# A change to a kernel

A Trainium2 kernel in raw Bass. Each change is traced through the code before it is run; then its result is given, and at the end why.

## The inputs

From the reference program:

~~~python
kernel_name = 'mk_lm_tower_d4_tok_ids256_r4_7a4506'
~~~

The reference program's inputs, by name, type and shape:

~~~text
x: int32 [64, 256]
itok_BS_0_255: int32 [64, 256]
itok_BS_0_511: int32 [64, 256]
itok_BS_0_127: int32 [64, 256]
itok_BS_0_63: int32 [64, 256]
itok_BS_0_3: int32 [64, 256]
L0_tok_E_et: float32 [64, 16]
L0_tok_E_fc: float32 [64, 16]
L0_tok_E_sc: float32 [128, 16]
L0_tok_E_of: float32 [128, 16]
L0_tok_E_tt: float32 [64, 16]
L0_tok_E_rc: float32 [4, 16]
L0_tok_W: float32 [64, 96]
L0_tok_b: float32 [64]
L0_tok_gamma: float32 [64]
L0_tok_beta: float32 [64]
L0_attn_Wq: float32 [64, 64]
L0_attn_Wk: float32 [64, 64]
L0_ffn_gamma: float32 [64]
L0_ffn_beta: float32 [64]
L0_ffn_Wr: float32 [64, 8]
L0_ffn_br: float32 [8]
L0_ffn_W1: float32 [8, 64, 128]
L0_ffn_b1: float32 [8, 128]
L0_ffn_W2: float32 [8, 128, 64]
L0_ffn_b2: float32 [8, 64]
L1_attn_w_qkv: float32 [64, 192]
L1_attn_b_qkv: float32 [192]
L1_attn_w_proj: float32 [64, 64]
L1_attn_b_proj: float32 [64]
L1_ffn_Wr: float32 [64, 8]
L1_ffn_br: float32 [8]
L1_ffn_W1: float32 [8, 64, 128]
L1_ffn_b1: float32 [8, 128]
L1_ffn_W2: float32 [8, 128, 64]
L1_ffn_b2: float32 [8, 64]
L1_ffn_gamma: float32 [64]
L1_ffn_beta: float32 [64]
L2_attn_WQ: float32 [64, 512]
L2_attn_WK: float32 [64, 512]
L2_attn_WV: float32 [64, 512]
L2_attn_Wout: float32 [512, 64]
L2_attn_bout: float32 [64]
L2_ffn_W_gat: float32 [64, 16]
L2_ffn_att_src: float32 [4, 4]
L2_ffn_att_dst: float32 [4, 4]
L2_ffn_b_gat: float32 [16]
L2_ffn_ln_gamma: float32 [16]
L2_ffn_ln_beta: float32 [16]
L2_ffn_W1: float32 [4, 64, 128]
L2_ffn_b1: float32 [4, 128]
L2_ffn_W2: float32 [4, 128, 64]
L2_ffn_b2: float32 [4, 64]
L2_ffn_edge_index: int32 [2, 262144]
L3_attn_w_qkv: float32 [64, 192]
L3_attn_w_proj: float32 [64, 64]
L3_attn_b_proj: float32 [64]
L3_attn_slopes: float32 [8]
L3_ffn_gate_w: float32 [64, 16]
L3_ffn_gate_b: float32 [16]
L3_ffn_w1: float32 [16, 64, 128]
L3_ffn_w2: float32 [16, 64, 128]
L3_ffn_w3: float32 [16, 128, 64]
~~~

## The kernel

This version passes the check below. Parts that the changes do not touch are left out, as marked.

~~~python
from contextlib import ExitStack
import concourse.bass as bass
from concourse import mybir
F32 = mybir.dt.float32
BF16 = mybir.dt.bfloat16
I32 = mybir.dt.int32
ACT = mybir.ActivationFunctionType
ALU = mybir.AluOpType
AX = mybir.AxisListType
ds = bass.ds
P = 128
D = 64
B, S = 64, 256
TOKENS = B * S
TILES = TOKENS // P
TPB = S // P
BIG = 1e30
def bc(ap, axis, n):
    shape = list(ap.shape)
    shape.insert(axis, n)
    return ap.unsqueeze(axis).broadcast_to(shape)
# ... lines 22 to 24 left out
def chain(eng, sem, i=0, per=0, base=0):
    n = [0]
    def link(ins):
        n[0] += 1
        ins.then_inc(sem, 1)
        eng.wait_ge(sem, base + i * per + n[0])
    link.count = n
    return link
class Stage:
    def __init__(self, nc, name):
        self.nc, self.name = nc, name
# ... lines 36 to 39 left out
    def sb(self, name, shape, dt=F32):
        return self.ctx.enter_context(self.nc.sbuf_tensor(f"{self.name}_{name}", shape, dt))
    def ps(self, name, shape, dt=F32):
        return self.ctx.enter_context(self.nc.psum_tensor(f"{self.name}_{name}", shape, dt))
    def sem(self, name):
        s = self.nc.alloc_semaphore(f"{self.name}_{name}")
        self.sems.append(s)
        return s
# ... lines 48 to 70 left out
def embed(nc, g, ids, tables, W, b):
# ... lines 72 to 77 left out
    NI = TILES // 4
# ... lines 79 to 82 left out
    with Stage(nc, "embed") as st:
# ... lines 84 to 103 left out
        cleared, loaded, own = st.sem("cleared"), st.sem("loaded"), st.sem("vec_own")
# ... lines 105 to 112 left out
        with nc.Block() as block:
# ... lines 114 to 153 left out
            def _(v):
# ... lines 155 to 161 left out
                vec.tensor_reduce(tot[:], w[:], AX.X, ALU.add, apply_absolute_value=True).then_inc(abs_sum, 1)
# ... lines 163 to 188 left out
                def collect(i):
                    v.wait_ge(z_full, i + 1)
                    to = g.H[:, 4 * i:4 * i + 4, :].rearrange("p (b t) d -> p b t d", b=2)
                    vec.tensor_reduce(to, sums(i % 2), AX.X, ALU.add).then_inc(z_read, 1)
# ... lines 193 to 204 left out
                v.wait_ge(z_read, NI)
            @block.tensor
            def _(pe):
# ... lines 208 to 221 left out
                def spread_ids(i):
                    pe.wait_ge(ids_cast, i // (NI // CASTS) + 1)
# ... lines 224 to 244 left out
def layernorm(nc, g, name, src, gamma=None, beta=None, keep=None, transposed=False, add=None, packed=False, doubled=False, constant=False, edges=None, drained=None, room=None):
    HT = 16
    NI = TILES // (2 * HT)
    N2 = D // 2
    with Stage(nc, name) as st:
# ... lines 250 to 256 left out
        params, own = st.sem("params"), st.sem("vec_own")
        var_ready, std_ready = st.sem("var_ready"), st.sem("std_ready")
        normed, turned, evacuated, kept = (st.sem(n) for n in ("normed", "turned", "evacuated", "kept"))
        copies = keep is not None and transposed
        doubled_in = st.sem("doubled_in")
        with nc.Block() as block:
            if doubled:
                @block.sync
                def _(sp):
                    for c in range(2 * NI):
                        sp.wait_ge(evacuated, 4 + 2 * (c + 1))
                        s = slice(c * HT * P, (c + 1) * HT * P)
                        sp.dma_start(g.XT[D:P, s], g.XT[0:D, s]).then_inc(doubled_in, 16)
                    sp.wait_ge(doubled_in, 16 * 2 * NI)
            if gamma is not None:
                @block.sync
                def _(sp):
# ... lines 274 to 277 left out
                    if drained is not None:
                        sp.wait_ge(*drained)
            @block.vector
            def _(v):
# ... lines 282 to 286 left out
                even, odd = stats[:, :, 1], stats[:, :, 4]
# ... lines 288 to 308 left out
                with v.Fori(0, NI) as i:
                    for n, step in enumerate(steps):
                        last = n == len(steps) - 1
                        for k in range(2):
                            s = ds((i * 2 + k) * HT, HT)
                            if n == 0:
                                if transposed:
                                    v.wait_ge(turned, 2 * i + k + 1)
                                if copies:
                                    v.wait_ge(kept, 2 * i + k + 1)
                            else:
                                v.wait_ge(own, base + i * 2 * (len(steps) - 1) + 2 * (n - 1) + k + 1)
                            to = to_keep[:, s, :] if last and to_keep is not None else xn[:, k]
                            m = step(to, src[:, s, :] if n == 0 else xn[:, k], s)
                            m.then_inc(normed if last else own, 1)
# ... lines 324 to 326 left out
            def _(act):
                act.wait_ge(var_ready, 1)
                nc.scalar.activation(std[:], var[:], ACT.Sqrt, bias=g.eps[:], scale=1.0 / D).then_inc(std_ready, 1)
                if transposed:
                    act.sem_inc(evacuated, 4)
                    if copies:
                        act.sem_inc(kept, 2)
                    with act.Fori(0, NI) as i:
                        for k in range(2):
                            if copies:
                                act.wait_ge(normed, 2 * i + k + 1)
                                nc.scalar.copy(keep[:, ds((i * 2 + k) * HT, HT), :], xn[:, k]).then_inc(kept, 1)
                            act.wait_ge(turned, 2 * i + k + 3)
                            if packed:
                                nc.scalar.copy(g.XT[:, ds((i * 2 + k) * (HT // 2) * P, HT // 2 * P)], pt[k][:]).then_inc(evacuated, 2)
                                continue
                            xt = g.XT[0:D, ds((i * 2 + k) * HT * P, HT * P)].rearrange("d (m two q) -> d m two q", two=2, q=P)
                            for odd in range(2):
                                nc.scalar.copy(xt[:, :, odd, :], pt[k][D * odd:D * odd + D, :].rearrange("d (m q) -> d m q", q=P)).then_inc(evacuated, 1)
            if transposed:
                @block.tensor
                def _(pe):
                    pe.sem_inc(turned, 2)
                    with pe.Fori(0, NI) as i:
                        for k in range(2):
                            pe.wait_ge(normed, 2 * i + k + 1)
                            pe.wait_ge(evacuated, 4 * i + 2 * k + 2)
                            for m in range(HT // 2):
# ... lines 355 to 361 stand in the diff
    if known:
        QT, BY_ACT, BY_POOL, BY_DVE = TILES, (1, 5), (3, 7), (0, 2, 4, 6)
        ORDER, OUT_DVE = (0, 3, 2, 1, 4, 7, 6, 5), (4, 7, 6)
    else:
        QT, BY_ACT, BY_POOL, BY_DVE = 2 * HT, (0, 2), (1, 3, 4), (5, 6, 7)
        ORDER, OUT_DVE = (0, 1, 2, 3, 4, 5, 6, 7), (5, 6)
    QUARTERS = TILES // QT
    OUT_ACT = tuple(n for n in ORDER if n not in OUT_DVE)
    ones = doubled or constant
    with Stage(nc, name) as st:
        if keep is None:
# ... lines 373 to 375 left out
        if again is not None:
            gb = st.sb("gb", [P, 2])
        pt = [st.ps(f"pt{k}", [P, HT // 2 * P]) for k in range(BUFS)]
        params, own, ones_made, pool_own = (st.sem(n) for n in ("params", "vec_own", "ones_made", "pool_own"))
# ... lines 380 to 382 left out
        first = 1 if ones else 0
        def place(n):
            if keep is not None:
                return keep[:, n * HT:(n + 1) * HT, :]
            for base, mine in ((0, BY_ACT), (2, BY_POOL), (4, BY_DVE)):
                if n in mine:
                    return xn[:, base + mine.index(n) % 2]
        def room_free(eng, n, mine):
            at = mine.index(n)
            if keep is None and at >= 2:
                eng.wait_ge(turned, ORDER.index(mine[at - 2]) + 1)
        def scale_known(eng, n):
            eng.wait_ge(scaled, n * HT // QT + 1)
        def out(eng, n, op, done):
            eng.wait_ge(turned, ORDER.index(n) + 1)
            p = pt[ORDER.index(n) % BUFS]
            if doubled:
                xt = g.XT[0:D, n * HT * P:(n + 1) * HT * P].rearrange("d (m two q) -> d m two q", two=2, q=P)
                for odd in range(2):
                    m = op(xt[:, :, odd, :], p[D * odd:D * odd + D, :].rearrange("d (m q) -> d m q", q=P))
            else:
                m = op(g.XT[:, n * (HT // 2) * P:(n + 1) * (HT // 2) * P], p[:])
            m.then_inc(done, 1)
# ... lines 406 to 411 stand in the diff
                            sp.dma_start(gb[half * D:half * D + D, n:n + 1], v.unsqueeze(1)).then_inc(params, 16)
                if doubled:
                    for n in ORDER:
                        if n in OUT_ACT:
                            sp.wait_ge(out_a, OUT_ACT.index(n) + 1)
                        else:
                            sp.wait_ge(out_v, OUT_DVE.index(n) + 1)
                        s = slice(n * HT * P, (n + 1) * HT * P)
                        sp.dma_start(g.XT[D:P, s], g.XT[0:D, s]).then_inc(doubled_in, 16)
# ... lines 421 to 426 stand in the diff
                    s = slice(n * HT, (n + 1) * HT)
                    scale_known(pool, n)
                    room_free(pool, n, BY_POOL)
                    to = place(n)[:, :, first:]
                    nc.gpsimd.tensor_tensor(to, src[:, s, first:], bc(mean[:, s], 2, D - first), ALU.subtract).then_inc(pool_own, 1)
                    pool.wait_ge(pool_own, at + 1)
                    nc.gpsimd.tensor_tensor(to, to, bc(rstd[:, s], 2, D - first), ALU.mult).then_inc(normed_p, 1)
            @block.vector
            def _(v):
                vec = nc.vector
                link = chain(v, own)
                def gather(q, part):
                    for t in range(q * QT + part * HT, q * QT + (part + 1) * HT):
                        m = vec.bn_stats(stats[:, t, :], src[:, t, :])
                    return m
                def moments(q):
                    s = slice(q * QT, (q + 1) * QT)
                    even, odd = stats[:, s, 1], stats[:, s, 4]
                    vec.tensor_tensor(mean[:, s], even, odd, ALU.add)
                    vec.tensor_tensor(var[:, s], stats[:, s, 2], stats[:, s, 5], ALU.add)
                    link(vec.tensor_tensor(gap[:, s], even, odd, ALU.subtract))
# ... lines 448 to 464 left out
                def norm(n):
# ... lines 466 to 469 left out
                    vec.tensor_tensor(to, to, bc(rstd[:, s], 2, D - first), ALU.mult).then_inc(normed_v, 1)
# ... lines 471 to 541 left out
            def _(pe):
                if ones:
                    pe.wait_ge(ones_made, 1)
                for at, n in enumerate(ORDER):
                    for done, mine in ((normed_a, BY_ACT), (normed_p, BY_POOL), (normed_v, BY_DVE)):
                        if n in mine:
                            pe.wait_ge(done, mine.index(n) + 1)
                    if at >= BUFS:
                        free = ORDER[at - BUFS]
                        if free in OUT_ACT:
                            pe.wait_ge(out_a, OUT_ACT.index(free) + 1)
                        else:
                            pe.wait_ge(out_v, OUT_DVE.index(free) + 1)
# ... lines 555 to 591 left out
def route(nc, g, name, Wr, br, E, ahead, probs=False):
    with Stage(nc, name) as st:
# ... lines 594 to 597 left out
        PAIRS = TILES // 2
        parts_n = max(1, PAIRS * E // 512)
        step = PAIRS // parts_n
        pl = st.ps("logits", [P, 2, PAIRS, E])
        loaded, own, part_full = st.sem("loaded"), st.sem("vec_own"), st.sem("part_full")
# ... lines 603 to 660 left out
class GateSplit:
    def __init__(self, nc, g, st, E, scratch):
        self.nc, self.g, self.E = nc, g, E
        self.g3 = g.GT[:, TOKENS // 2:].rearrange("p (t c) -> p t c", c=D)
        self.rest = scratch
        self.pt = [st.ps(f"gt{k}", [P, 8 * P], BF16) for k in range(2)]
        self.split, self.turned, self.moved, self.zeroed = (
            st.sem(n) for n in ("gates_split", "gates_turned", "gates_moved", "gates_zeroed"))
    def gpsimd(self):
        self.nc.gpsimd.memset(self.g.GT[:, TOKENS // 2:].bitcast(F32), 0.0).then_inc(self.zeroed, 1)
    def vector(self, eng, link, G):
        v, E = self.nc.vector, self.E
        hi, mid, lo = (self.g3[:, :, n * E:(n + 1) * E] for n in range(3))
        eng.wait_ge(self.zeroed, 1)
        link(v.tensor_copy(hi, G))
        link(v.tensor_tensor(self.rest, G, hi, ALU.subtract))
        link(v.tensor_copy(mid, self.rest))
        link(v.tensor_tensor(self.rest, self.rest, mid, ALU.subtract))
        v.tensor_copy(lo, self.rest).then_inc(self.split, 1)
# ... lines 680 to 718 left out
class ExpertTables:
    def __init__(self, nc, st, W1, W2, b1=None, b2=None, Wg=None):
        E, _, F = W1.shape
        self.nc, self.E, self.F, self.gated = nc, E, F, Wg is not None
        self.sources = W1, W2, b1, b2, Wg
        self.w1 = st.sb("w", [P, E, F])
        self.wg = st.sb("wg", [P, E, F]) if self.gated else None
        self.w2 = st.sb("w2", [F, E, D])
        self.b1s, self.b2f = (None, None) if self.gated else (st.sb("b1", [F, E]), st.sb("b2f", [P, D]))
        self.pick = st.sb("pick", [P, E, P], BF16)
        self.loaded, self.cleared, self.picked = st.sem("loaded"), st.sem("cleared"), st.sem("picked")
        self.LOADS = 5 if self.gated else 10
    def sync(self, sp):
        W1, W2, b1, b2, Wg = self.sources
        E, halves, loaded = self.E, (slice(0, D), slice(D, P)), self.loaded
        for half in halves:
            sp.dma_start(self.w1[half], W1.rearrange("e d f -> d e f")).then_inc(loaded, 16)
        if self.gated:
            for half in halves:
                sp.dma_start(self.wg[half], Wg.rearrange("e d f -> d e f")).then_inc(loaded, 16)
        sp.dma_start(self.w2[:], W2.rearrange("e f d -> f e d")).then_inc(loaded, 16)
        if not self.gated:
            with self.nc.allow_non_contiguous_dma(reason="small bias, turned"):
                sp.dma_start(self.b1s[:], b1.rearrange("e f -> f e")).then_inc(loaded, 16)
            sp.wait_ge(self.cleared, 2)
            for base in (0, D):
                for n in range(3):
                    sp.dma_start(self.b2f[base + n * E:base + (n + 1) * E, :], b2).then_inc(loaded, 16)
    def gpsimd(self, pool):
        pick = self.pick
        self.nc.gpsimd.memset(pick[:].rearrange("p e q -> p (e q)").bitcast(F32), 0.0).then_inc(self.cleared, 1)
        if not self.gated:
            self.nc.gpsimd.memset(self.b2f[:], 0.0).then_inc(self.cleared, 1)
        pool.wait_ge(self.cleared, 1 if self.gated else 2)
        done = 0
        for base in (0, D):
            for n in range(3):
                self.nc.gpsimd.affine_select(out=pick[:], in_=pick[:], compare_op=ALU.not_equal, fill=1.0, base=-base - n * self.E,
                                             pattern=[[-1, self.E], [0, P]], channel_multiplier=1).then_inc(self.picked, 1)
                done += 1
                pool.wait_ge(self.picked, done)
def experts(nc, g, name, tables, target=None, hide=0, measure=False):
# ... lines 761 to 766 left out
    loaded, picked = tables.loaded, tables.picked
    halves = [slice(0, D), slice(D, P)]
    with Stage(nc, name) as st:
# ... lines 770 to 775 left out
        hp = [st.ps(f"hp{s}", [F, 2, U]) for s in range(SLOTS)]
# ... lines 777 to 780 left out
        own = st.sem("vec_own")
# ... lines 782 to 784 left out
        with nc.Block() as block:
# ... lines 786 to 790 left out
            def _(pe):
# ... lines 792 to 800 left out
                def first(u):
# ... lines 802 to 915 left out
def allocate(nc, ctx):
    g = Shared()
    def sb(name, shape, dt=F32):
        return ctx.enter_context(nc.sbuf_tensor(name, shape, dt))
    g.H = sb("H", [P, TILES, D])
    g.X = sb("X", [P, TILES, D])
    g.XT = sb("XT", [P, TOKENS])
    g.GT = sb("GT", [P, TOKENS], BF16)
# ... lines 924 to 939 left out
def attn0(nc, g, I):
    scale = D ** -0.5
    halves = [slice(0, D), slice(D, P)]
    W = D + 1
    with Stage(nc, "attx") as kept:
# ... lines 945 to 947 left out
        with Stage(nc, "atta") as st:
# ... lines 949 to 965 left out
            with nc.Block() as block:
# ... lines 967 to 1027 left out
                def _(act):
                    def exps(b):
                        act.wait_ge(max_ready, b + 1)
                        if b >= 2:
                            act.wait_ge(turned, b - 1)
                        for q in range(TPB):
                            m = nc.scalar.activation(prob[:, b % 2, q, :].rearrange("p (a k) -> p a k", a=TPB), score_region(b)[:, :, q, :],
                                                     ACT.Exp, bias=nm[:, b % 2, q:q + 1], scale=scale)
                        m.then_inc(prob_ready, 1)
# ... lines 1037 to 1081 left out
def attn2(nc, g, q, I):
# ... lines 1083 to 1088 left out
    with Stage(nc, "attc") as st:
        room = g.X[0:D].rearrange("p t d -> p (t d)").rearrange("p (n c) -> p n c", c=HEADS * D)
        W = {w: room[:, n, :] for n, w in enumerate(("WQ", "WK", "WV"))}
# ... lines 1092 to 1122 left out
        with nc.Block() as block:
# ... lines 1124 to 1257 left out
            def _(act):
# ... lines 1259 to 1262 left out
                def exps(b, hp):
                    act.wait_ge(max_ready, 4 * b + hp + 1)
                    if 4 * b + hp >= 2:
                        act.wait_ge(totaled, 4 * b + hp - 1)
                    for n in range(2):
                        for a in range(TPB):
                            m = nc.scalar.activation(prob[:, hp % 2, n, a, :], sc[(0, 1, 1, 0)[hp]][:, n, a * S:(a + 1) * S], ACT.Exp,
                                                     bias=nm[:, b % 2, n, hp, a:a + 1], scale=scale)
                    m.then_inc(summed, 1)
# ... lines 1272 to 1371 left out
def attn1(nc, g, I):
    turned_norm(nc, g, "ln_attb", g.H, constant=True)
    HEADS, DH, NEIGHBOURS = 8, 8, 31
    SETS, GROUPS, ROWS = 2, 4, 32
# ... lines 1376 to 1381 left out
    with Stage(nc, "attb") as st:
# ... lines 1383 to 1410 left out
        with nc.Block() as block:
# ... lines 1412 to 1536 left out
            def _(act):
                def exps(b):
                    act.wait_ge(st_full, b + 1)
                    if b:
                        act.wait_ge(o_full, b)
                    nc.scalar.activation(g.X[:, 0:TILES // 4, :].rearrange("p t d -> p (t d)"), r2[:].rearrange("p c n -> p (c n)"), ACT.Exp,
                                         scale=scale).then_inc(prob_ready, 1)
# ... lines 1544 to 1619 left out
def attn3(nc, g, I):
    turned_norm(nc, g, "ln_attd", g.H, known=True)
    HEADS, DH = 8, 8
    SETS, GROUPS, ROWS = 2, 4, 32
# ... lines 1624 to 1845 left out
def route_sequences(nc, g, name, Wr, br, E, ahead):
    capacity = float(-(-TOKENS * 5 // (4 * E)))
    with Stage(nc, name) as st:
# ... lines 1849 to 1857 left out
        loaded, own = st.sem("loaded"), st.sem("vec_own")
# ... lines 1859 to 1928 left out
EDGES = 262144
# ... lines 1930 to 1935 left out
class EdgeOrder:
    def __init__(self, nc, g, q, st):
# ... lines 1938 to 1943 left out
        self.index = st.sb("index", [P, TILES], I32)
        self.stepped, self.loaded, self.signs_own = st.sem("stepped"), st.sem("edges_in"), st.sem("signs_own")
        self.swapped = [st.sem(f"swapped{h}") for h in range(2)]
        self.gathered = [st.sem(f"gathered{k}") for k in range(2)]
# ... lines 1948 to 1987 left out
        vec = self.nc.vector
        link = chain(v, self.signs_own)
# ... lines 1990 to 1997 left out
    def vector(self, v):
        vec, n = self.nc.vector, self.at["vector"]
        self.at["vector"] += 1
        kind, k, b, part, parity, *swaps = self.slots[n]
        src, to, other = self.bufs[parity], self.bufs[1 - parity], self.other
# ... lines 2003 to 2028 left out
        else:
            d = k - self.row_bits
            first = b == d - 1
# ... lines 2032 to 2039 left out
    def sync(self, sp):
        n = self.at["sync"]
        self.at["sync"] += 1
        kind, k, b, part, parity = self.slots[n][0:5]
        d = k - self.row_bits
        if kind == "merge" and b > 0:
            result, bit = parity, b - 1
        elif kind == "within" and b == 0 and self.row_bits <= k < EDGES.bit_length() - 1:
            result, bit = 1 - parity, k - self.row_bits
        else:
            return
        cols = slice(part * (ROW // 2), (part + 1) * (ROW // 2))
        sp.wait_ge(self.stepped, n + 1)
        for mine, theirs in self.partners(bit):
            sp.dma_start(self.other[mine, cols], self.bufs[result][theirs, cols]).then_inc(self.swapped[part], 16)
# ... lines 2055 to 2058 left out
    def search(self, pool):
        gp, g = self.nc.gpsimd, self.g
        C = 16
# ... lines 2062 to 2065 left out
        places = [flat[:, 9 * 512 + n * C * wide:9 * 512 + (n + 1) * C * wide] for n in range(2)]
# ... lines 2067 to 2070 left out
        def look(table, width, turn, counts):
            rooms = [x[:, 0:C * width].rearrange("p (c w) -> p c w", w=width) for x in places]
            def fetch(n):
                for c in range(n * C, (n + 1) * C):
                    gp.indirect_dma_start(out=rooms[n % 2][:, c - n * C, :], out_offset=None, in_=table,
                                          in_offset=bass.IndirectOffsetOnAxis(ap=self.index[:, c:c + 1], axis=0)
                                          ).then_inc(self.gathered[n % 2], 16)
            fetch(0)
            for n in range(chunks):
# ... lines 2080 to 2082 left out
                pool.wait_ge(self.gathered[n % 2], 16 * C * (turn * chunks // 2 + n // 2 + 1))
# ... lines 2084 to 2104 left out
HEADS2, CH = 4, 16
TAB = CH + HEADS2
ST = 2 * HEADS2 + CH
class Gat:
    def __init__(self, nc, g, ctx):
        def sb(name, shape, dt=F32):
            return ctx.enter_context(nc.sbuf_tensor("gat_" + name, shape, dt))
        flat = g.X[:].rearrange("p t d -> p (t d)")
        self.keys, self.dst, self.src_row, self.keep = (flat[:, n * ROW:(n + 1) * ROW] for n in range(4))
        self.start_row, self.end_row = (sb(n, [P, TILES], I32) for n in ("start_row", "end_row"))
        self.first_row = sb("first_row", [P, 1], I32)
        self.first_end = sb("first_end", [P, 1], I32)
        self.t_table = nc.dram_tensor("gat_node_table", [TOKENS, TAB], F32).ap()
        self.t_dst = nc.dram_tensor("gat_dst_table", [TOKENS, HEADS2], F32).ap()
        self.t_starts = nc.dram_tensor("gat_starts", [EDGES + TOKENS, HEADS2], F32).ap()
        self.t_state = nc.dram_tensor("gat_states", [EDGES + 1, ST], F32).ap()
        self.t_carry = nc.dram_tensor("gat_carries", [P, ST], F32).ap()
        self.t_end = nc.dram_tensor("gat_end_rows", [TOKENS, 1], I32).ap()
        self.t_edge_dst = nc.dram_tensor("gat_row_ends", [2, P], I32).ap()
        self.t_place = nc.dram_tensor("gat_places", [HOT_COLUMNS, P], F32).ap()
        self.t_keys = nc.dram_tensor("gat_keys", [P, ROW], F32).ap()
        self.t_samples = nc.dram_tensor("gat_samples", [P, SAMPLES], F32).ap()
        self.t_blocks = nc.dram_tensor("gat_blocks", [P * SAMPLES, ROW // SAMPLES], F32).ap()
    def lows(self, g):
        return g.XT[:, TOKENS - HOT_COLUMNS:TOKENS]
    def tables(self, nc, ctx):
        self.table = ctx.enter_context(nc.sbuf_tensor("gat_table", [P, TILES, TAB], F32))
        self.a_dst = ctx.enter_context(nc.sbuf_tensor("gat_a_dst", [P, TILES, HEADS2], F32))
# ... lines 2133 to 2136 left out
def lane_of_nodes(nc, g, q, order):
    with Stage(nc, "ends") as st:
# ... lines 2139 to 2145 left out
        made, own, floats, sampled, hot_ready, counted, copied, summed = (
            st.sem(n) for n in ("made", "vec_own", "floats", "sampled", "hot_ready", "counted", "copied", "summed"))
        keys, dst, spare = order.sorted_keys(), order.other.bitcast(I32), order.spare()
        with nc.Block() as block:
# ... lines 2150 to 2173 left out
            def _(v):
# ... lines 2175 to 2197 left out
                vec.tensor_copy(order.index[:], order.lane[:]).then_inc(order.lanes_ready, 1)
def locate_runs(nc, g, q, order):
    with Stage(nc, "runs") as st:
# ... lines 2201 to 2204 left out
        own, shift_ready, shifted, ends_ready, ends_out = (
            st.sem(n) for n in ("vec_own", "shift_ready", "shifted", "ends_ready", "ends_out"))
        start = order.start
        with nc.Block() as block:
            @block.sync
            def _(sp):
                sp.wait_ge(ends_ready, 1)
                with nc.allow_non_contiguous_dma(reason="two columns, turned"):
                    sp.dma_start(q.t_edge_dst.rearrange("two p -> p two"), ends[:]).then_inc(ends_out, 16)
# ... lines 2214 to 2252 left out
GROUPS, PER_GROUP = 4, 5
ON_PE = GROUPS * PER_GROUP
BY_DMA = CHUNK - ON_PE
CHUNKS = ROW // CHUNK
# ... lines 2257 to 2259 left out
class HotPlaces:
    def __init__(self, nc, g, q, st):
        self.nc, self.g = nc, g
        room = g.XT[:, TOKENS // 2:TOKENS // 2 + 4 * HOT_COLUMNS].rearrange("p (k n) -> p k n", k=4)
        self.src = q.src_row.bitcast(I32).rearrange("p (n c) -> p n c", c=CHUNK)[:, :, BY_DMA:]
        self.whole, self.place, self.turned, self.low_whole = (room[:, k] for k in range(4))
        self.low = q.lows(g)
        self.blocks = HOT_COLUMNS // P
        self.pt = st.ps("places", [P, 2 * 512])
        self.table = q.t_place.rearrange("(b c) e -> c b e", c=P)
        self.split, self.placed, self.places_turned, self.places_moved, self.places_out = (
            st.sem(n) for n in ("split", "placed", "places_turned", "places_moved", "places_out"))
    def vector(self, v):
        vec = self.nc.vector
        by_chunk = lambda ap: ap.rearrange("p (n c) -> p n c", c=ON_PE)
        vec.tensor_scalar(by_chunk(self.whole.bitcast(I32)), self.src, 5, None, ALU.logical_shift_right).then_inc(self.split, 1)
        vec.tensor_scalar(by_chunk(self.low_whole.bitcast(I32)), self.src, LOW_PLACES - 1, None, ALU.bitwise_and).then_inc(self.split, 1)
        v.wait_ge(self.split, 2)
        vec.tensor_copy(self.place, self.whole.bitcast(I32)).then_inc(self.placed, 1)
        vec.tensor_copy(self.low, self.low_whole.bitcast(I32)).then_inc(self.placed, 1)
        v.wait_ge(self.placed, 2)
# ... lines 2281 to 2283 left out
            m = self.nc.tensor.transpose(self.pt[:, b * P:(b + 1) * P], self.place[:, b * P:(b + 1) * P], self.g.ident[:])
        m.then_inc(self.places_turned, 1)
    def scalar(self, act):
        act.wait_ge(self.places_turned, 1)
        for a, b in ((0, 512), (512, HOT_COLUMNS)):
            m = self.nc.scalar.copy(self.turned[:, a:b], self.pt[:, a:b])
        m.then_inc(self.places_moved, 1)
# ... lines 2291 to 2308 stand in the diff
        with nc.Block() as block:
            @block.sync
            def _(sp):
                sp.dma_start(q.t_end.rearrange("(p t) c -> p (t c)", p=P), q.end_row[:]).then_inc(ends_out, 16)
                sp.dma_start(w[0:D, :], W).then_inc(loaded, 16)
# ... lines 2314 to 2327 stand in the diff
                sp.wait_ge(places.places_out, 16)
                sp.wait_ge(gathered, 16)
                sp.wait_ge(scattered, 16 * TILES)
                sp.dma_start(q.t_starts[0:EDGES, :].rearrange("(p f) c -> p f c", p=P)[:, 0, :], first[:]).then_inc(firsts_out, 16)
                sp.wait_ge(firsts_out, 16)
            @block.tensor
            def _(pe):
# ... lines 2335 to 2342 stand in the diff
                places.scalar(act)
            @block.vector
# ... lines 2345 to 2362 stand in the diff
            @block.gpsimd
            def _(pool):
                nc.gpsimd.iota(lane_end[:], pattern=[[0, 1]], base=ROW - 1, channel_multiplier=ROW).then_inc(lane_end_made, 1)
                pool.wait_ge(lane_end_made, 1)
                pool.wait_ge(ends_out, 16)
# ... lines 2368 to 2376 stand in the diff
                pool.wait_ge(out, 48)
                nc.gpsimd.indirect_dma_start(
                    out=first[:], out_offset=None, in_=q.t_dst,
                    in_offset=bass.IndirectOffsetOnAxis(ap=q.first_row[:], axis=0)).then_inc(gathered, 16)
                pool.wait_ge(gathered, 16)
class RunningSoftmax:
    def __init__(self, st, parts, C, decay=None, reset=None):
        self.C = C
        self.diff = st.sb("diff", [parts, 2, C, HEADS2])
        self.reset = st.sb("reset", [parts, C]) if reset is None else reset
        self.decay = st.sb("decay", [parts, C, HEADS2]) if decay is None else decay
        self.addend = st.sb("addend", [parts, C, HEADS2 + CH])
    def maxima(self, v, link, out, before, e, keep):
        C = self.C
        link(v.tensor_scalar(self.reset[:], keep, -1.0, BIG, ALU.add, ALU.mult))
# ... lines 2392 to 2398 left out
    def sums(self, v, link, out, before, keep, values, weights=None):
        C = self.C
# ... lines 2401 to 2417 left out
def edge_softmax(nc, g, q, att_src):
    C = CHUNK
    NI = CHUNKS // 2
# ... lines 2421 to 2423 left out
    with Stage(nc, "edges") as st:
# ... lines 2425 to 2431 left out
        keep = own_p[:, 1024:1024 + 2 * C].rearrange("p (k c) -> p k c", k=2)
# ... lines 2433 to 2435 left out
        a_dst, e = st.sb("a_dst", [P, C, HEADS2]), st.sb("e", [P, C, HEADS2])
# ... lines 2437 to 2447 left out
        att = st.sb("att", [P, CH])
        prod = st.sb("prod", [P, PER_GROUP, CH])
# ... lines 2450 to 2452 left out
        places = q.t_place.rearrange("c e -> (c e)")
# ... lines 2454 to 2458 left out
        own, idx_ready, rows_used, passed, diff_ready, exped, state_ready, starts_used = (
            st.sem(n) for n in ("vec_own", "idx_ready", "rows_used", "pool_passed", "diff_ready", "exped",
                                "state_ready", "starts_used"))
        gathered, starts_in, stored = ([st.sem(f"{n}{k}") for k in range(2)] for n in ("gathered", "starts_in", "stored"))
        lanes_in = [st.sem(f"lanes_in{j}") for j in range(GROUPS)]
        with nc.Block() as block:
            @block.sync
            def _(sp):
                src = q.t_starts[0:EDGES, :].rearrange("(p f) c -> p f c", p=P)
                dst = q.t_state[0:EDGES, :].rearrange("(p f) c -> p f c", p=P)
                sp.dma_start(att[:], att_src.rearrange("h e -> (h e)").partition_broadcast(P)).then_inc(att_in, 16)
                sp.sem_inc(stored[0], 16)
                sp.sem_inc(stored[1], 16)
                def columns(n, j):
# ... lines 2473 to 2477 left out
                    sp.dma_start(lanes[:, j].rearrange("p t e -> p (t e)"),
                                 places[ds(at, PER_GROUP * P)].partition_broadcast(P)).then_inc(lanes_in[j], 16)
                def two(i, more):
                    for k in range(2):
                        sp.wait_ge(starts_used, 2 * i + k + 1)
                        sp.dma_start(starts[:, k], src[:, ds((2 * i + k) * C, C), :]).then_inc(starts_in[k], 16)
                    for k in range(2):
                        if k < more:
                            for j in range(GROUPS):
                                columns(2 * i + k + 3, j)
                        sp.wait_ge(state_ready, 2 * i + k + 1)
                        sp.dma_start(dst[:, ds((2 * i + k) * C, C), :], state[:, k]).then_inc(stored[k], 16)
# ... lines 2490 to 2496 left out
                for k in range(2):
                    sp.wait_ge(stored[k], 16 * (NI + 1))
            @block.gpsimd
            def _(pool):
                nc.gpsimd.iota(nodes_i[:], pattern=[[1, BLOCKS]], base=0, channel_multiplier=BLOCKS).then_inc(numbered, 1)
                nc.gpsimd.iota(lows_i[:], pattern=[[1, LOW]], base=0, channel_multiplier=0).then_inc(numbered, 1)
                with pool.Fori(0, NI) as i:
                    for k in range(2):
                        pool.wait_ge(idx_ready, 2 * i + k + 1)
                        wait_apart(pool, rows_used, 2 * i + k + 1, passed)
                        for c in range(BY_DMA):
                            nc.gpsimd.indirect_dma_start(
                                out=rows[:, k, c, :], out_offset=None, in_=q.t_table,
                                in_offset=bass.IndirectOffsetOnAxis(ap=idx[:, k, c:c + 1], axis=0)).then_inc(gathered[k], 16)
            @block.tensor
            def _(pe):
                def fetch(n, t, k):
                    if t % PER_GROUP == 0:
                        wait_apart(pe, hot_ready, n * GROUPS + t // PER_GROUP + 1, pe_passed)
# ... lines 2516 to 2523 left out
                with pe.Fori(0, NI) as i:
# ... lines 2525 to 2528 left out
            def _(act):
                act.sem_inc(fetched_in, BANKS)
                def take(n, t, k):
                    group = n * GROUPS + t // PER_GROUP
                    if t % PER_GROUP == 0:
                        wait_apart(act, selected, group + 1, act_passed)
                    act.wait_ge(bank_full, n * ON_PE + t + 1)
                    nc.scalar.copy(fetched[:, (k * GROUPS + t // PER_GROUP) % 2, t % PER_GROUP].rearrange("p c u -> p (c u)"),
                                   banks[(k * ON_PE + t) % BANKS][:]).then_inc(fetched_in, 1)
# ... lines 2538 to 2552 stand in the diff
            def _(v):
                vec = nc.vector
                PER = 7
                vec.memset(last_dst[:], 0.0).then_inc(own, 1)
                vec.memset(state[:, 1, C - 1, HEADS2:], 0.0).then_inc(own, 1)
                vec.memset(state[:, 1, C - 1, 0:HEADS2], -BIG).then_inc(own, 1)
                v.sem_inc(rows_used, 2)
# ... lines 2560 to 2565 left out
                v.wait_ge(own, BEFORE)
                def prepare(n, j):
                    group = n * GROUPS + j
                    at = low[:, ds(n * ON_PE + j * PER_GROUP, PER_GROUP)]
                    vec.tensor_tensor(mask[j], bc(lows[:], 1, PER_GROUP), bc(at, 2, LOW), ALU.is_equal).then_inc(hot_masked, 1)
                    v.wait_ge(lanes_in[j], 16 * n + 16)
                    vec.tensor_tensor(hot[:, j * PER_GROUP:(j + 1) * PER_GROUP, :].rearrange("p t (b e) -> p t b e", e=P),
                                      bc(lanes[:, j], 2, BLOCKS), bc(bc(nodes, 1, PER_GROUP), 3, P),
                                      ALU.is_equal).then_inc(hot_ready, 1)
                    v.wait_ge(hot_ready, group + 1)
                def select(n, j, k):
                    group = n * GROUPS + j
                    at = fetched[:, (k * GROUPS + j) % 2]
                    to = rows[:, k, BY_DMA + j * PER_GROUP:BY_DMA + (j + 1) * PER_GROUP, :]
                    v.wait_ge(fetched_in, n * ON_PE + (j + 1) * PER_GROUP + BANKS)
                    v.wait_ge(hot_masked, group + 1)
                    vec.tensor_tensor(at, at, bc(mask[j], 2, CH), ALU.mult).then_inc(weighed, 1)
                    v.wait_ge(weighed, 3 * group + 1)
                    vec.reduce_sum(to[:, :, 0:CH], at, AX.X).then_inc(selected, 1)
                    v.wait_ge(selected, group + 3)
                    vec.tensor_tensor(prod[:], to[:, :, 0:CH], bc(att[:], 1, PER_GROUP), ALU.mult).then_inc(weighed, 1)
                    v.wait_ge(weighed, 3 * group + 2)
                    vec.reduce_sum(to[:, :, CH:TAB], prod[:].rearrange("p t (h e) -> p t h e", h=HEADS2), AX.X).then_inc(weighed, 1)
                    v.wait_ge(weighed, 3 * group + 3)
                def chunk(c, k, i, ahead):
# ... lines 2591 to 2602 left out
                    v.wait_ge(gathered[k], 16 * BY_DMA * i + 16 * BY_DMA)
# ... lines 2604 to 2610 left out
                    soft.maxima(vec, link, state[:, k], before, e[:], keep[:, k]).then_inc(diff_ready, 1)
                    v.wait_ge(exped, turn + 1)
                    soft.sums(vec, rows_done, state[:, k], before, keep[:, k], rows[:, k]).then_inc(state_ready, 1)
# ... lines 2614 to 2616 left out
                values = q.table[:, :, 0:CH].rearrange("p (b u) c -> p b c u", b=BLOCKS)
# ... lines 2618 to 2630 left out
                vec.tensor_copy(nodes, nodes_i[:]).then_inc(numbered, 1)
                vec.tensor_copy(lows[:], lows_i[:]).then_inc(numbered, 1)
                v.wait_ge(numbered, 4)
                v.wait_ge(split, 2 * PARTS - 1)
                v.wait_ge(att_in, 16)
                for j in range(GROUPS):
                    prepare(0, j)
# ... lines 2638 to 2644 stand in the diff
                            prepare(2 * i + k + 2, j)
                        chunk(2 * i + k, k, i, True)
                for j in range(GROUPS):
                    select(2 * NI - 1, j, 1)
                chunk(2 * (NI - 1), 0, NI - 1, False)
                chunk(2 * NI - 1, 1, NI - 1, False)
def carry_states(nc, g, q):
    with Stage(nc, "carry") as st:
        flat = g.X[0:1].rearrange("p t d -> p (t d)")
# ... lines 2654 to 2658 left out
        carry, first, merged = (st.sb(n, [P, ST]) for n in ("carry", "first", "merged"))
        joins = st.sb("joins", [P, 1])
        weight = st.sb("weight", [P, 2, HEADS2])
        part = st.sb("part", [P, HEADS2 + CH])
        soft = RunningSoftmax(st, 1, P)
        loaded, moved, own, diff_ready, exped, done, first_in, weighed, merged_ready, stored = (
            st.sem(n) for n in ("loaded", "moved", "vec_own", "diff_ready", "exped", "done", "first_in",
                                "weighed", "merged_ready", "stored"))
        firsts_in, cleared, carried = (st.sem(n) for n in ("firsts_in", "cleared", "carried"))
        with nc.Block() as block:
            @block.sync
            def _(sp):
# ... lines 2671 to 2674 left out
                sp.wait_ge(cleared, 1)
# ... lines 2676 to 2681 left out
            def _(pool):
                at = bass.IndirectOffsetOnAxis(ap=q.first_end[:], axis=0)
                nc.gpsimd.indirect_dma_start(out=first[:], out_offset=None, in_=q.t_state, in_offset=at).then_inc(first_in, 16)
# ... lines 2685 to 2695 left out
            def _(v):
# ... lines 2697 to 2701 left out
                vec.memset(prior[:], -1).then_inc(cleared, 1)
# ... lines 2703 to 2720 left out
                vec.tensor_tensor(weight[:, 1, :], first[:, 0:HEADS2], merged[:, 0:HEADS2], ALU.subtract).then_inc(diff_ready, 1)
# ... lines 2722 to 2730 left out
def node_gates(nc, g, q, b_gat, gamma, beta, ahead):
    E = 4
    GROUPS = 4
    GT = TILES // GROUPS
    with Stage(nc, "gates") as st:
# ... lines 2736 to 2745 left out
        own, loaded, diff_ready, exped, var_ready, std_ready = (
            st.sem(n) for n in ("vec_own", "loaded", "diff_ready", "exped", "var_ready", "std_ready"))
        gathered = [st.sem(f"gathered{n}") for n in range(GROUPS)]
        gates = GateSplit(nc, g, st, E, tmp[:])
        with nc.Block() as block:
# ... lines 2751 to 2757 left out
            def _(v):
# ... lines 2759 to 2763 left out
                for n in range(GROUPS):
                    s = slice(n * GT, (n + 1) * GT)
                    v.wait_ge(gathered[n], 16 * GT)
# ... lines 2767 to 2799 left out
            def _(act):
# ... lines 2801 to 2804 left out
                nc.scalar.activation(mean[:], mean[:], ACT.Sqrt, bias=g.eps[:], scale=1.0 / CH).then_inc(std_ready, 1)
# ... lines 2806 to 2808 left out
            def _(pool):
                for t in range(TILES):
                    nc.gpsimd.indirect_dma_start(
                        out=run[:, t, :], out_offset=None, in_=q.t_state,
                        in_offset=bass.IndirectOffsetOnAxis(ap=q.end_row[:, t:t + 1], axis=0)).then_inc(gathered[t // GT], 16)
                parts["pool"](pool)
                gates.gpsimd()
                ahead.gpsimd(pool)
            @block.tensor
# ... lines 2818 to 2829 stand in the diff
        experts(nc, g, "expc", tables, target=g.H, measure=True)
def forward(nc, g, I, out):
    ids = [I[k] for k in ("x", "itok_BS_0_255", "itok_BS_0_511", "itok_BS_0_127", "itok_BS_0_63", "itok_BS_0_3")]
    tables = [I["L0_tok_E_" + k] for k in ("et", "fc", "sc", "of", "tt", "rc")]
    with ExitStack() as ctx:
        q = Gat(nc, g, ctx)
        with Stage(nc, "order") as st:
# ... lines 2837 to 2839 left out
            layernorm(nc, g, "ln_tok", g.H, I["L0_tok_gamma"], I["L0_tok_beta"], keep=g.H, edges=I["L2_ffn_edge_index"])
            attn0(nc, g, I)
            turned_norm(nc, g, "ln_in0", g.H, again=(I["L0_ffn_gamma"], I["L0_ffn_beta"]))
            with Stage(nc, "expa_in") as kept:
                tables_a = ExpertTables(nc, kept, I["L0_ffn_W1"], I["L0_ffn_W2"], I["L0_ffn_b1"], I["L0_ffn_b2"])
                route(nc, g, "routa", I["L0_ffn_Wr"], I["L0_ffn_br"], 8, ahead=tables_a)
                experts(nc, g, "expa", tables_a, target=g.H, hide=HIDDEN["expa"])
# ... lines 2847 to 2886 left out
~~~

## The check

Each version is built for the chip and then run in the instruction-level simulator with its race detector on. The run must end, and the outputs must be finite and agree with the reference within bounds. A version can fail by a data race, a semaphore race, a deadlock, NaN or inf, wrong values, a read of memory that it has not written, or a refusal by the build. The simulator fills memory that was never written with NaN and refuses most reads of bytes that still belong to an earlier tile.

## Change 1, to the kernel above

~~~diff
--- before.py
+++ after.py
@@ -355,7 +355,7 @@
                                 t = nc.tensor.transpose(pt[k][:, m * P:(m + 1) * P],
                                                         xn[:, k, 2 * m:2 * m + 2, :].rearrange("p m d -> p (m d)"), g.ident[:])
                             t.then_inc(turned, 1)
-def turned_norm(nc, g, name, src, keep=None, doubled=False, constant=False, known=False, again=None):
+def turned_norm(nc, g, name, src, keep=None, doubled=False, constant=False, known=False, again=None, aside=None):
     HT = 16
     N2 = D // 2
     BUFS = 4
@@ -406,6 +406,8 @@
         with nc.Block() as block:
             @block.sync
             def _(sp):
+                if aside is not None:
+                    aside.sync(sp)
                 if again is not None:
                     for n, v in enumerate(again):
                         for half in range(2):
@@ -421,6 +423,8 @@
                     sp.wait_ge(doubled_in, 16 * len(ORDER))
             @block.gpsimd
             def _(pool):
+                if aside is not None:
+                    aside.gpsimd(pool)
                 if ones:
                     nc.gpsimd.memset(xn[:, :, :, 0:1], 1.0).then_inc(ones_made, 1)
                 for at, n in enumerate(BY_POOL):
@@ -2291,18 +2295,32 @@
     def sync(self, sp):
         sp.wait_ge(self.places_moved, 1)
         sp.dma_start(self.table, self.turned.rearrange("p (b e) -> p b e", e=P)).then_inc(self.places_out, 16)
-def node_logits(nc, g, q, W, att_src, att_dst):
+class ZeroStarts:
+    def __init__(self, nc, g, q, st):
+        self.nc, self.q = nc, q
+        self.zeros = g.GT[:].bitcast(F32)[:, 0:(EDGES + TOKENS) * HEADS2 // P // 4]
+        self.cleared, self.zeroed = st.sem("zeros_cleared"), st.sem("starts_zeroed")
+    def sync(self, sp):
+        sp.wait_ge(self.cleared, 1)
+        starts = self.q.t_starts.rearrange("(p m) c -> p (m c)", p=P)
+        step = self.zeros.shape[1]
+        for n in range(4):
+            sp.dma_start(starts[:, n * step:(n + 1) * step], self.zeros[:]).then_inc(self.zeroed, 16)
+    def gpsimd(self, pool):
+        self.nc.gpsimd.memset(self.zeros[:], 0.0).then_inc(self.cleared, 1)
+def node_logits(nc, g, q, W, att_src, att_dst, zeros):
     with Stage(nc, "nodes") as st:
         w = st.sb("w", [P, CH])
         att = st.sb("att", [P, 2, CH])
         prod = st.sb("prod", [P, TILES, CH])
-        zeros = st.sb("zeros", [P, (EDGES + TOKENS) * HEADS2 // P // 4])
+        BOUNDS = (0, 32, 80, TILES)
+        PIECES = len(BOUNDS) - 1
         first = st.sb("first", [P, HEADS2])
         lane_end = st.sb("lane_end", [P, 1], I32)
         neutral = st.sb("neutral", [1, ST])
-        hp = st.ps("h", [P, 2, TILES // 2, CH])
-        own, loaded, cleared, full, tabled, out, zeroed, scattered, gathered, firsts_out = (
-            st.sem(n) for n in ("vec_own", "loaded", "cleared", "full", "tabled", "out", "zeroed", "scattered",
+        hp = [[st.ps(f"h{n}{odd}", [P, (BOUNDS[n + 1] - BOUNDS[n]) // 2, CH]) for odd in range(2)] for n in range(PIECES)]
+        own, loaded, cleared, full, tabled, out, scattered, gathered, firsts_out = (
+            st.sem(n) for n in ("vec_own", "loaded", "cleared", "full", "tabled", "out", "scattered",
                                 "gathered", "firsts_out"))
         ends_out, end_gathered, lane_end_made = (st.sem(n) for n in ("ends_out", "end_gathered", "lane_end_made"))
         places = HotPlaces(nc, g, q, st)
@@ -2314,14 +2332,10 @@
                 sp.dma_start(w[D:P, :], W).then_inc(loaded, 16)
                 for n, t in enumerate((att_src, att_dst)):
                     sp.dma_start(att[:, n, :], t.rearrange("h e -> (h e)").partition_broadcast(P)).then_inc(loaded, 16)
-                sp.wait_ge(cleared, 3)
-                starts = q.t_starts.rearrange("(p m) c -> p (m c)", p=P)
-                step = zeros.shape[1]
-                for n in range(4):
-                    sp.dma_start(starts[:, n * step:(n + 1) * step], zeros[:]).then_inc(zeroed, 16)
+                sp.wait_ge(cleared, 2)
                 sp.dma_start(q.t_state[EDGES:EDGES + 1, :], neutral[:]).then_inc(out, 16)
                 places.sync(sp)
-                sp.wait_ge(tabled, 2)
+                sp.wait_ge(tabled, 2 * PIECES)
                 sp.dma_start(q.t_table.rearrange("(p t) c -> p t c", p=P), q.table[:]).then_inc(out, 16)
                 sp.dma_start(q.t_dst.rearrange("(p t) c -> p t c", p=P), q.a_dst[:]).then_inc(out, 16)
                 sp.wait_ge(out, 48)
@@ -2335,8 +2349,11 @@
                 pe.wait_ge(loaded, 64)
                 for t in range(TILES):
                     half, c = slice(D * (t % 2), D * (t % 2) + D), t // 2
-                    m = nc.tensor.matmul(hp[:, t % 2, c, :], g.XT[half, c * P:(c + 1) * P], w[half, :], start=True, stop=True)
-                m.then_inc(full, 1)
+                    n = sum(t >= bound for bound in BOUNDS[1:])
+                    m = nc.tensor.matmul(hp[n][t % 2][:, (t - BOUNDS[n]) // 2, :], g.XT[half, c * P:(c + 1) * P], w[half, :],
+                                         start=True, stop=True)
+                    if t + 1 in BOUNDS:
+                        m.then_inc(full, 1)
                 places.tensor(pe)
             @block.scalar
             def _(act):
@@ -2345,18 +2362,21 @@
             def _(v):
                 vec = nc.vector
                 link = chain(v, own)
-                vec.memset(zeros[:], 0.0).then_inc(cleared, 1)
                 vec.memset(neutral[:, HEADS2:], 0.0).then_inc(cleared, 1)
                 vec.memset(neutral[:, 0:HEADS2], -BIG).then_inc(cleared, 1)
+                v.wait_ge(loaded, 64)
+                for n in range(PIECES):
+                    ts, PT = slice(BOUNDS[n], BOUNDS[n + 1]), BOUNDS[n + 1] - BOUNDS[n]
+                    h = q.table[:, ts, 0:CH]
+                    v.wait_ge(full, n + 1)
+                    for odd in range(2):
+                        m = vec.tensor_copy(h.rearrange("p (m two) c -> p two m c", two=2)[:, odd], hp[n][odd][:])
+                    link(m)
+                    for k, logits in enumerate((q.a_dst[:, ts, :], q.table[:, ts, CH:TAB])):
+                        link(vec.tensor_tensor(prod[:, ts, :], h, bc(att[:, 1 - k, :], 1, PT), ALU.mult))
+                        vec.reduce_sum(logits, prod[:, ts, :].rearrange("p t (h e) -> p t h e", h=HEADS2), AX.X).then_inc(tabled, 1)
+                        v.wait_ge(tabled, 2 * n + k + 1)
                 places.vector(v)
-                v.wait_ge(full, 1)
-                v.wait_ge(loaded, 64)
-                h = q.table[:, :, 0:CH]
-                link(vec.tensor_copy(h.rearrange("p (m two) c -> p two m c", two=2), hp[:]))
-                for n, logits in enumerate((q.table[:, :, CH:TAB], q.a_dst[:])):
-                    link(vec.tensor_tensor(prod[:], h, bc(att[:, n, :], 1, TILES), ALU.mult))
-                    vec.reduce_sum(logits, prod[:].rearrange("p t (h e) -> p t h e", h=HEADS2), AX.X).then_inc(tabled, 1)
-                    v.wait_ge(tabled, n + 1)
                 v.wait_ge(lane_end_made, 1)
                 v.wait_ge(end_gathered, 16)
                 link(vec.tensor_tensor(q.first_end[:], q.first_end[:], lane_end[:], ALU.min))
@@ -2368,9 +2388,10 @@
                 nc.gpsimd.indirect_dma_start(
                     out=q.first_end[:], out_offset=None, in_=q.t_end,
                     in_offset=bass.IndirectOffsetOnAxis(ap=q.first_row[:], axis=0)).then_inc(end_gathered, 16)
-                pool.wait_ge(tabled, 2)
-                pool.wait_ge(zeroed, 64)
+                pool.wait_ge(zeros.zeroed, 64)
                 for t in range(TILES):
+                    if t in BOUNDS:
+                        pool.wait_ge(tabled, 2 * BOUNDS.index(t) + 1)
                     nc.gpsimd.indirect_dma_start(
                         out=q.t_starts, out_offset=bass.IndirectOffsetOnAxis(ap=q.start_row[:, t:t + 1], axis=0),
                         in_=q.a_dst[:, t, :], in_offset=None).then_inc(scattered, 16)
@@ -2538,15 +2559,16 @@
                 def exps(n):
                     act.wait_ge(diff_ready, n + 1)
                     nc.scalar.activation(soft.diff[:], soft.diff[:], ACT.Exp).then_inc(exped, 1)
-                def two(n, first):
+                def two(n, behind):
                     for k in range(2):
                         for t in range(ON_PE):
                             take(n + k, t, k)
-                            if t == PER_GROUP and not first:
-                                exps(n + k - 2)
-                two(0, True)
-                with act.Fori(1, NI) as i:
-                    two(2 * i, False)
+                            if t == PER_GROUP and behind[k] is not None:
+                                exps(n + k - behind[k])
+                two(0, (None, 1))
+                two(2, (None, 2))
+                with act.Fori(2, NI) as i:
+                    two(2 * i, (2, 2))
                 exps(2 * NI - 2)
                 exps(2 * NI - 1)
             @block.vector
@@ -2638,7 +2660,13 @@
                 for j in range(GROUPS):
                     select(0, j, 0)
                     prepare(1, j)
-                with v.Fori(0, NI - 1) as i:
+                chunk(0, 0, 0, True)
+                for k in range(2):
+                    for j in range(GROUPS):
+                        select(k + 1, j, 1 - k)
+                        prepare(k + 2, j)
+                chunk(1, 1, 0, True)
+                with v.Fori(1, NI - 1) as i:
                     for k in range(2):
                         for j in range(GROUPS):
                             select(2 * i + k + 1, j, 1 - k)
@@ -2818,12 +2846,13 @@
             def _(pe):
                 gates.tensor(pe)
 def ffn2(nc, g, q, I):
-    turned_norm(nc, g, "ln_f2", g.H, known=True)
     with Stage(nc, "expc_in") as kept:
+        zeros = ZeroStarts(nc, g, q, kept)
+        turned_norm(nc, g, "ln_f2", g.H, known=True, aside=zeros)
         tables = ExpertTables(nc, kept, I["L2_ffn_W1"], I["L2_ffn_W2"], I["L2_ffn_b1"], I["L2_ffn_b2"])
         with ExitStack() as ctx:
             q.tables(nc, ctx)
-            node_logits(nc, g, q, I["L2_ffn_W_gat"], I["L2_ffn_att_src"], I["L2_ffn_att_dst"])
+            node_logits(nc, g, q, I["L2_ffn_W_gat"], I["L2_ffn_att_src"], I["L2_ffn_att_dst"], zeros)
             edge_softmax(nc, g, q, I["L2_ffn_att_src"])
             carry_states(nc, g, q)
             node_gates(nc, g, q, I["L2_ffn_b_gat"], I["L2_ffn_ln_gamma"], I["L2_ffn_ln_beta"], ahead=tables)
~~~

### Trace

1. The diff in order.
 - `turned_norm`: gains `aside`; `aside.sync(sp)` and `aside.gpsimd(pool)` run first on their engines.
 - `ZeroStarts`: zero source moved to `g.GT`, semaphores `zeros_cleared` and `starts_zeroed`, four stores to `t_starts`.
 - `node_logits`: SBUF `zeros` gone, `hp` split in six PSUM tensors, `BOUNDS = (0, 32, 80, TILES)`; waits on `cleared` and `tabled` changed.
 - tensor block: piece index, `full` incremented per piece.
 - vector block: `places.vector(v)` after the pieces, a_dst before the table logits.
 - pool block: waits on `zeros.zeroed`, then on `tabled` per piece.
 - `edge_softmax`: `exps` and `chunk(0, ...)` moved earlier, both loops start one trip later.
 - `ffn2`: `turned_norm` inside `expc_in`, with `zeros` passed on.

2. Sizes of the zero source. (262144 + 16384) * 4 / 128 / 4 = 2176 fp32, 8704 bytes. `g.GT` is 16384 bf16, so its fp32 view has 8192 columns and 0:2176 lies inside. `starts` is [128, 8704]; four steps of 2176 cover it exactly. The memset is SBUF on GpSimd, in fp32, which is legal.

3. Who orders the zeroes? Pool memset increments `cleared` to 1; sp waits 1, then four DMAs raise `zeroed` to 64. The pool waits for 64 before the first scatter. The Trainium skill says that only the full count shows landed data, and 64 is the whole of all four. The write-after-write on `t_starts` closes with `pool.wait_ge(zeros.zeroed, 64)`. The DMAs stay in flight across the end of the `ln_f2` block, but the semaphores belong to `kept`, which outlives it.

4. Does anything else touch GT 0:2176 meanwhile? `GateSplit`'s `g3` view and its memset use `TOKENS // 2:` in bf16, so fp32 columns from 4096. `HotPlaces` uses XT from column 8192. `turned_norm` with neither `doubled` nor `keep` writes XT up to 8 * 8 * 128 = 8192 columns. The place of its `xn` (lines 373 to 375) is left out, so it cannot be checked. Later writers of GT come after `sp.wait_ge(scattered, 16 * TILES)`, itself behind the zeroed wait. No printed line conflicts.

5. PE pieces. t=0: n=0, column 0, tensor `h00`. t=31: n=0, odd, column 15, and t+1=32 raises `full` to 1. t=32: n=1, column 0. t=79: column 23, `full` 2. t=80: n=2; t=127: column 23, `full` 3. Column counts are 16, 24, 24, so indices fit. All bounds are even, so parity matches the copy `[:, odd]`.

6. PSUM banks. The six tensors take 1024, 1024 and four times 1536 bytes; `places` takes 4096. Each in its own bank gives 6 + 2 = 8 banks, exactly the memory. Could they be packed instead? Then `h11` would span 3584 to 5120 and `h20` 5120 to 6656, sharing bank 2 while PE writes one and Vector reads the other; `h00` and `h01` would also share bank 0 between row tiles 0 and 64. The Trainium skill calls both collisions. No printed line gives the placement of `psum_tensor`. The split by `odd`, the parity that picks the row tile, and the exact total of eight fit one bank per tensor. This stays the largest open risk. Other PSUM live here is not printed; `ExpertTables` and `ZeroStarts` take none.

7. Vector pieces. n=0: wait `full` 1, two PSUM to SBUF copies with one PSUM input each, `link(m)` on the second. Does the first copy need its own wait? The queue is strict FIFO, and the linked second copy finishes before the multiply. Then k=0: multiply by `att[:, 1]` (att_dst), reduce to `a_dst`, `tabled` 1, wait 1. k=1: `att[:, 0]`, reduce to table CH:TAB, `tabled` 2. The swapped order keeps the right vector for each target. n=1 gives 3 and 4; n=2 gives 5 and 6. `prod` is rewritten only after the wait on `tabled`.

8. Pool waits. t=0: 2*0+1 = 1, a_dst piece 0 done. t=32: 3, piece 1's a_dst. t=80: 5. The scatter reads only `a_dst[:, t, :]` of finished pieces, while Vector writes others. sp waits for 2 * 3 = 6 before storing both tables. `cleared` now has two memsets and a wait of 2. No increment comes from a second engine.

9. Deadlock in `node_logits`? sp issues the four loads, waits `cleared` 2, then `places.sync` waits `places_moved`. That needs `places.vector`, which follows the pieces, which need `full` from PE and `loaded` 64. PE issues all matmuls before `places.tensor`. Nothing in the pieces needs sp after the loads. The pool's `end_gathered` is ahead of its `tabled` wait, so Vector's later wait is met. No cycle is visible.

10. `exps` order on ScalarE. `two(0, (None, 1))`: at k=1, exps(0). `two(2, (None, 2))`: at k=1, exps(2+1-2) = exps(1). i=2: exps(2), exps(3). i=NI-1: exps(2NI-4), exps(2NI-3). The tail does 2NI-2 and 2NI-1. Each once, in order.

11. Does early `chunk(0, 0, 0, True)` hang? It waits for `exped` 1, which ScalarE reaches after take(1, 5), group 5. `wait_apart(act, selected, 6)`: `select` waits for `group + 3` after its own increment, so the base is 2 and six means group 3 selected, which is `select(0, 3, 0)`, issued before chunk 0. PE for group 5 needs `hot_ready` 6; `prepare(1, 3)` has raised it to 8. ScalarE progresses, so the wait is met.

12. `chunk(1, 1, 0, True)`: exps(1) follows take(3, 5), group 13, which needs `selected` 14, group 11 = `select(2, 3, 0)`, and `hot_ready` 14 with `prepare(3, 3)` giving 16. Both precede chunk 1. Middle trip i=1: select(3), prepare(4), chunk(2), whose exps(2) comes in ScalarE's i=2 after take(4, 5), group 17; selected group 15 is `select(3, 3, 1)` and prepare(4) is done. Last trip and tail are the old ones.

13. sp against the new order: `two(0)` first loads both `starts` buffers, then `columns(3, j)`. Chunk 0 needs starts 0 only. prepare(2) needs the third lanes load, from the left-out preamble, which can rely at most on prepare(1), already issued. prepare(3) needs `columns(3)`, which can follow prepare(2). The base of `starts_used` is left out, but the `starts_used` waits come before both loads in either version.

14. Buffers in the new order. `select(1, j, 1)` writes `rows[:, 1]`, while chunk 0 used `rows[:, 0]`; `select(2, j, 0)` writes `rows[:, 0]` after chunk 0. `mask[j]` is rewritten by prepare(n+1, j) only after select(n, j). The chunk arguments as Python integers have the form of `chunk(2 * NI - 1, 1, NI - 1, False)`.

15. Weighing. Counts, order and arithmetic agree. The riskiest new access is Vector's read of `hp[n][odd]` beside PE writes of the next piece: data is closed by `v.wait_ge(full, n + 1)`, banks by the six separate `st.ps` tensors if each has its bank. If they pack, a bank conflict would be met; hidden use of GT in `turned_norm` would be the second risk. The forecast is a pass.

Verdict before the run: it passes the check (chance of passing: 70 in 100).

### Result

The version passed the check.

## Why change 1 passed

A near version deadlocked:

~~~text
DeadlockException: Deadlock detected!
simulate(): machine quiescent with 17 timeline(s) still parked — deadlock:
  The program has branches, so an instruction said to be still to come may never run.
  Core 0: PE is stuck at I-32428 (Matmult, kernel.py:2288): nodes_placed (Sem118) is 0 and must be >= 1. Nothing found on this core adds to it under that name.
  Core 0: DVE is stuck at I-32894 (EventSemaphore, just after kernel.py:2381): barrier_Pool_Activation_PE_DVE_SP_release (Sem97) is 0 and must be >= 1. PL I-32899 (EventSemaphore, just before kernel.py:49) would add 4, but comes 5 instructions after I-32881, where PL is stuck; 23 more instructions woul
~~~

From that version to this one:

~~~diff
--- before.py
+++ after.py
@@ -2377,4 +2377,5 @@
                         vec.reduce_sum(logits, prod[:, ts, :].rearrange("p t (h e) -> p t h e", h=HEADS2), AX.X).then_inc(tabled, 1)
                         v.wait_ge(tabled, 2 * n + k + 1)
+                places.vector(v)
                 v.wait_ge(lane_end_made, 1)
                 v.wait_ge(end_gathered, 16)
~~~

The tightest point is the handshake through `places`, which crosses four engines. The change keeps the vector block's one `places.vector(v)`, but where the call stood ahead of the `full` wait it now follows the three pieces. `places.vector` is the only printed code that raises `placed`: its two `tensor_copy` calls each end in `.then_inc(self.placed, 1)`. PE transposes `self.place`, ScalarE waits on `places_turned`, and sync waits on `places_moved` before it waits on `tabled` and stores the tables.

The near version lacks exactly that line. Its message shows PE stuck at a `Matmult` because `nodes_placed` is 0, must be at least 1, and nothing adds to it. DVE had finished the block and stood at the barrier. Pool is also reported stuck, likely at `pool.wait_ge(out, 48)`, since sync cannot reach the two table stores; the message does not name its wait.

The rule comes from the code and is confirmed by the message: a wait needs an increment that some engine still issues. The late place makes no cycle. The pieces need only `loaded` 64 and `full` 1 to 3. Sync issues those loads earlier, and PE issues all 128 matmuls before `places.tensor(pe)`. The simulator pass does not settle how the chip behaves; no chip run is shown.

The trace in hindsight. The forecast was right. Step 9 decided it: it follows sync's `places_moved` wait to `places.vector` and finds that the pieces need nothing from sync after the loads. Steps 4, 6 and 13 rest partly on left-out lines or a guess: where `xn` lies, whether each PSUM tensor takes its own bank, and the lanes preamble with the base of `starts_used`. The pass removes the doubts about a build refusal, a reported bank conflict and a hang in this program. It does not show the PSUM placement itself. The packing in step 6, had it occurred, is not run.

To carry over. When a change moves a helper call that holds a semaphore's only increments, check that the call is still present, and that everything ahead of it on its engine can finish without what its increments release.
